# A change to a kernel

A Trainium2 kernel in raw Bass. Each change is traced through the code before it is run; then its result is given, and at the end why.

## The inputs

From the reference program:

~~~python
kernel_name = 'mk_gnn_resnorm_d2_gnn_r32_81ebd7'
~~~

The reference program's inputs, by name, type and shape:

~~~text
x: float32 [3125, 256]
src: int32 [53125]
dst: int32 [53125]
edge_attr_64: float32 [53125, 64]
edge_weight: float32 [53125]
L0_gnn_W1: float32 [256, 256]
L0_gnn_b1: float32 [256]
L0_gnn_W2: float32 [256, 256]
L0_gnn_b2: float32 [256]
L1_gnn_eps: float32 []
L1_gnn_ee_w1: float32 [64, 256]
L1_gnn_ee_b1: float32 [256]
L1_gnn_ee_w2: float32 [256, 256]
L1_gnn_ee_b2: float32 [256]
L1_gnn_w1: float32 [256, 1024]
L1_gnn_b1: float32 [1024]
L1_gnn_g1: float32 [1024]
L1_gnn_be1: float32 [1024]
L1_gnn_w2: float32 [1024, 1024]
L1_gnn_b2: float32 [1024]
L1_gnn_g2: float32 [1024]
L1_gnn_be2: float32 [1024]
L1_gnn_w3: float32 [1024, 256]
L1_gnn_b3: float32 [256]
L1_gnn_bn_g: float32 [256]
L1_gnn_bn_b: float32 [256]
~~~

## The kernel

This version passes the check below. Parts that the changes do not touch are left out, as marked.

~~~python
from contextlib import ExitStack
import concourse.bass as bass
from concourse import mybir
F32 = mybir.dt.float32
F32R = mybir.dt.float32r
I32 = mybir.dt.int32
ALU = mybir.AluOpType
ACT = mybir.ActivationFunctionType
AX_X = mybir.AxisListType.X
N, E, D, ED, H = 3125, 53125, 256, 64, 1024
P = 128
BLOCKS = -(-N // P)
TILES = E // N
LAST_ROWS = N - (BLOCKS - 1) * P
LAST_TILES = -(-E // P) - (BLOCKS - 1) * TILES
ROWS_PADDED = BLOCKS * P
EDGES_PADDED = BLOCKS * TILES * P
EDGES = [1, 4]
PAIRS = [(0, 2), (2, 2), (4, 2), (6, 2), (8, 2), (10, 2), (12, 2), (14, 2), (16, 1)]
# ... lines 20 to 26 stand in the diff
LEAD = 3
AHEAD = 4
ENDING = 3
CHUNKS = [(0, 6), (6, 6), (12, 5)]
KD = D // 128
KH = H // 128
ROWS, LOW = 33, 32
# ... lines 34 to 37 left out
def wait(eng, sem, value):
    if isinstance(value, int) and value <= 0:
        return
    eng.wait_ge(sem, value)
class Near:
    skewed = True
    def __init__(self, edge):
# ... lines 45 to 49 left out
        self.ahead = [k for k in range(LAST_PAIRS, NP) if PAIRS[k][0] + PAIRS[k][1] <= TILES - edge]
    def sum_inc(self, p, c):
        if isinstance(p, int) and p == 1 and c in self.ahead:
            return 0
        if isinstance(p, int) and p == 1 and c == LAST_PAIRS - 1:
# ... lines 55 to 68 left out
    def row_free(self, p, k):
# ... lines 70 to 73 left out
        if PAIRS[k][0] + PAIRS[k][1] <= TILES - self.edge:
            return 0 if p == 1 and k >= LAST_PAIRS else SUMS * (p - 1) + k + 1
# ... lines 76 to 106 left out
def has_pair(b, k):
    return exists(b) and (k < LAST_PAIRS or not is_last(b))
def near_sum_steps(b):
    first = 1 if isinstance(b, int) and b == 0 else 0
    last = LAST_PAIRS if is_last(b) else SUMS
# ... lines 112 to 114 left out
def near_inc(b, c):
    if isinstance(b, int) and b == 0 and c == 1:
        return 2
    if is_last(b) and c == LAST_PAIRS - 1:
# ... lines 119 to 122 left out
def sum_steps_at(p):
    first = 1 if isinstance(p, int) and p == 1 else 0
    last = LAST_PAIRS if isinstance(p, int) and p == 0 else SUMS
    return [c for c in range(first, last)]
def sum_inc_at(p, c):
    if isinstance(p, int) and p == 1 and c == 1:
        return 2
    if isinstance(p, int) and p == 0 and c == LAST_PAIRS - 1:
        return SUMS - c
    return 1
def gnn_program(nc, x, xT, src, dst, weight, attrT, w1T, w2T, bias01, bias02, eps_in, ee_w1, ee_b1row, ee_b1,
# ... lines 134 to 137 left out
    table_dram = nc.dram_tensor("table_dram", (ROWS_PADDED + 1, 2 * D), F32).ap()
    with ExitStack() as keep:
        def sb(name, shape, dt, ctx=keep):
            return ctx.enter_context(nc.sbuf_tensor(name, shape, dt))
        def psum(name, shape, ctx):
            return ctx.enter_context(nc.psum_tensor(name, shape, F32))
        def sem(name, ctx=keep):
# ... lines 145 to 151 stand in the diff
        early_src = sb("early_src", [P, TILES], F32)
        early_idx = sb("early_idx", [P, TILES], I32)
        w_in = sem("w_in")
        eps_t = sb("eps_t", [P, 1], F32)
        ln_eps = sb("ln_eps", [P, 1], F32)
        with ExitStack() as ca:
            def sa(name, shape, dt):
                return sb(name, shape, dt, ca)
            def ma(name):
                return sem(name)
            oh = sb("oh", [P, OH_SLOTS, P], F32R)
            res = sb("res", [P, D], F32)
            weights_base = nc.sbuf_base
            w1_raw = sa("w1_raw", [128, KD, H], F32)
            w2_raw = sa("w2_raw", [128, KH, H], F32)
            w3_raw = sa("w3_raw", [128, KH, D], F32)
            attr = sa("attr", [ED + 1, TILES * P], F32)
            raw_base = nc.sbuf_base
            raw = sa("raw", [P, TILES, D], F32)
            msg_base = nc.sbuf_base
# ... lines 172 to 188 stand in the diff
            idx = [sa(f"idx{c}", [P, m], I32) for c, (_, m) in enumerate(CHUNKS)]
            bad_sum = sa("bad_sum", [P, len(EDGES)], F32)
# ... lines 191 to 204 stand in the diff
            eb2 = sa("eb2", [P, D], F32)
            eps_raw = sa("eps_raw", [P, 1], F32)
            warm = sa("warm", [P, 1], F32)
            xs = sa("xs", [P, D], F32)
            xr = sa("xr", [P, D], F32)
            xTb = sa("xTb", [128, KD, P], F32)
            s_r = sa("s_r", [P, 2 * D], F32)
# ... lines 212 to 223 stand in the diff
            hb = [sa(f"hb{n}", [P, D], F32) for n in range(2)]
            ps_sum = [psum(f"ps_sum{n}", [P, 512], ca) for n in range(2)]
            ps_e = [psum(f"ps_e{n}", [P, 512], ca) for n in range(3)]
            ps_t = psum("ps_t", [128, 512], ca)
            ps_d = psum("ps_d", [P, 512], ca)
            ps_w = psum("ps_w", [P, 512], ca)
            consts = ma("consts")
            edges_in = ma("edges_in")
            src_in, weight_in, we1_in = ma("src_in"), ma("weight_in"), ma("we1_in")
            idx_ready = [ma(f"idx_ready{c}") for c in range(3)]
            attr_in = [ma(f"attr_in{c}") for c in range(3)]
            gathered = [ma(f"gathered{j}") for j in range(TILES)]
            issued = ma("issued")
            xs_in, xr_in, xT_in = ma("xs_in"), ma("xr_in"), ma("xT_in")
            xr_last_in, xT_read = ma("xr_last_in"), ma("xT_read")
            pool_ready = ma("pool_ready")
            ones_row = ma("ones_row")
            prep = ma("prep")
            bad_ready, bad_total, level_ready = ma("bad_ready"), ma("bad_total"), ma("level_ready")
            rel_ready = ma("rel_ready")
            bias0_ready = ma("bias0_ready")
            edge_net = ma("edge_net")
            high = ma("high")
            message = ma("message")
            oh_ready = ma("oh_ready")
            summed = ma("summed")
            s_ready = ma("s_ready")
            s_turned = ma("s_turned")
            sT_ready = ma("sT_ready")
            dense = ma("dense")
            edge_dense = ma("edge_dense")
            dd = ma("dd")
            da = ma("da")
            dd_end = [ma(f"dd_end{n}") for n in range(ENDING)]
            da_end = [ma(f"da_end{n}") for n in range(ENDING)]
            x1_stored, hb_stored = ma("x1_stored"), ma("hb_stored")
            table_stored = ma("table_stored")
            zero_made, zero_stored = ma("zero_made"), ma("zero_stored")
# ... lines 262 to 268 stand in the diff
            N_CONST = 16 * 14
            def ending(b):
                return isinstance(b, int) and b >= BLOCKS - ENDING
            def dd_of(b):
                return (dd_end[b - (BLOCKS - ENDING)], 0) if ending(b) else (dd, DD * b)
            def da_of(b):
                return (da_end[b - (BLOCKS - ENDING)], 0) if ending(b) else (da, DA * b)
            def after(eng, counter, b, n):
                made, at = counter(b)
                if exists(b):
                    wait(eng, made, at + n)
            def edge_bank(b):
                return ps_e[b - (BLOCKS - 3)] if isinstance(b, int) and b >= BLOCKS - 2 else ps_w
            def x1_at(b, par):
                return raw[:, 0, :] if is_last(b) else x1[par]
            def table_at(b, par):
                return last_table if is_last(b) else table[par]
# ... lines 286 to 291 left out
            def rows(ap, b):
                return ap[bass.ds(b * P, P), :]
# ... lines 294 to 309 left out
        with ExitStack() as cb:
            def s2(name, shape, dt):
                return sb(name, shape, dt, cb)
            def m2(name):
                return sem(name)
            def place(address):
                assert nc.sbuf_base <= address
                if nc.sbuf_base < address:
                    s2(f"unused{address}", [P, (address - nc.sbuf_base) // 4], F32)
                assert nc.sbuf_base == address
            assert nc.sbuf_base == weights_base
            w1_low = s2("w1_low", [128, KD, H], F32R)
            w2_low = s2("w2_low", [128, KH, H], F32R)
            w3_low = s2("w3_low", [128, KH, D], F32R)
            w1_high = s2("w1_high", [128, KD, H], F32R)
            a1 = s2("a1", [128, 2, KH, P], F32R)
            zero2 = s2("zero2", [P, P], F32)
            place(raw_base + 8 * 4 * D)
            bias = s2("bias", [P, 2 * H + D], F32)
            place(msg_base)
            w2_high = s2("w2_high", [128, KH, H], F32R)
            place(msg_base + 8 * 16 * D)
            grow = s2("grow", [P, TILES, 2 * D], F32R)
            hT = s2("hT", [128, 2, KD * P], F32R)
            place(spare_base)
            bng, bnb = s2("bng", [P, D], F32), s2("bnb", [P, D], F32)
# ... lines 336 to 358 stand in the diff
            ps_tr = psum("ps_tr", [128, 2, 512], cb)
            ps_y = psum("ps_y", [P, 512], cb)
            consts2 = m2("consts2")
# ... lines 362 to 400 left out
            pieces += [tuple(w[:, k:k + KH // 2, :] for w in (w3_raw, w3_high, w3_low)) for k in (0, KH // 2)]
# ... lines 402 to 424 left out
            def a_of(layer, p):
                if isinstance(p, int) and (layer, p) in ((0, LAST), (1, LAST - 1)):
                    return (a2, a1)[layer]
                return (a1, a2)[layer]
# ... lines 429 to 432 left out
        def _(sp):
# ... lines 434 to 445 left out
            for row in (0, LOW):
                sp.dma_start(b0_raw[row:row + 1, 0, :], bias01).then_inc(consts, 16)
                sp.dma_start(b0_raw[row:row + 1, 1, :], bias02).then_inc(consts, 16)
# ... lines 449 to 459 left out
            def load_w3(k):
                sp.dma_start(w3_raw[:, bass.ds(k * KH // 2, KH // 2), :], piece(m_w3, k, H // 2))\
                  .then_inc(w_in, 16)
            def load_near_attr(q, c):
                wait(sp, edge_net, NP * (q - 1) + 3 * c + 3)
                load_attr(q, c)
            def load_xs(b):
                wait(sp, s_ready, b)
                sp.nop(nofuse=True)
                sp.dma_start(xs[:, :], rows(x, b)).then_inc(xs_in, 16)
            def load_xT(b):
                wait(sp, xT_read, b)
                sp.nop(nofuse=True)
                sp.dma_start(xTb[:, :, :], xT[:, :, bass.ds(b * P, P)]).then_inc(xT_in, 16)
            def load_xr(b):
                after(sp, dd_of, b - 1, X_READ)
                sp.nop(nofuse=True)
                sp.dma_start(xr[:, :], rows(x, b)).then_inc(xr_in, 16)
            def store_table(b, par):
                wait(sp, table_stored, 16 * b)
                sp.nop(nofuse=True)
                wait(sp, x1_stored, 16 * b)
                sp.nop(nofuse=True)
                put_table(b, par)
            def put_table(b, par):
                after(sp, dd_of, b, TABLE_MADE)
                sp.nop(nofuse=True)
                sp.dma_start(rows(table_dram, b),
                             table_at(b, par)[:, :, :].rearrange("p a d -> p (a d)").bitcast(F32))\
                  .then_inc(table_stored, 16)
                sp.dma_start(rows(x1_dram, b), x1_at(b, par)[:, :]).then_inc(x1_stored, 16)
            def store_hb(b, par):
                wait(sp, hb_stored, 16 * b)
                sp.nop(nofuse=True)
                after(sp, dd_of, b, HB_MADE)
                sp.nop(nofuse=True)
                sp.dma_start(rows(hbase_dram, b), hb[par][:, :]).then_inc(hb_stored, 16)
# ... lines 497 to 503 left out
            def second_stage():
                def load_hb(p, b):
                    wait(sp, h_ready, p)
                    sp.nop(nofuse=True)
                    sp.dma_start(hbx[:, :], rows(hbase_dram, b)).then_inc(hb_in, 16)
                def load_x1(p, b):
                    wait(sp, fin, FIN * (p - 1) + X1_READ)
                    sp.nop(nofuse=True)
                    sp.dma_start(x1f[:, :], rows(x1_dram, b)).then_inc(x1_in, 16)
                def store(p, b):
# ... lines 514 to 517 left out
                    else:
                        sp.dma_start(rows(out, b), res[:, :]).then_inc(out_stored, 16)
                def load_bias(layer):
                    source, width = ((m_b1, H), (m_b2, H), (m_b3, D))[layer]
                    sp.dma_start(bias[:, layer * H:layer * H + width], source).then_inc(bias_in[layer], 16)
# ... lines 523 to 535 left out
                def near():
# ... lines 537 to 543 left out
                    sp.dma_start(hbx[:, :], rows(x1_dram, block_at(LAST))).then_inc(x1_last_in, 16)
# ... lines 545 to 562 left out
            with sp.If(lvl > 0):
# ... lines 564 to 566 left out
                for b in range(BLOCKS - ABSENT_BLOCKS, BLOCKS):
                    sp.dma_start(rows(table_dram, b), s_r[:, :]).then_inc(zero_stored, 16)
                sp.dma_start(table_dram[ZERO_ROW:ZERO_ROW + 1, :], s_r[0:1, :]).then_inc(zero_stored, 16)
# ... lines 570 to 585 left out
                        load(k)
                sp.dma_start(res[:, :], rows(x, BLOCKS - 1)).then_inc(xr_last_in, 16)
                load_xs(BLOCKS - 1)
                load_xT(BLOCKS - 1)
# ... lines 590 to 596 stand in the diff
                store_table(BLOCKS - 2, 1)
                put_table(BLOCKS - 1, 0)
                load_bias(1)
                store_hb(BLOCKS - 2, 1)
# ... lines 601 to 603 left out
            with sp.Else():
                sp.wait_ge(prep, 3)
                sp.dma_start(table_dram[ZERO_ROW:ZERO_ROW + 1, :].rearrange("r (k n) -> (r k) n", n=P),
# ... lines 607 to 615 left out
                def general_block(b):
# ... lines 617 to 619 left out
                    with sp.Fori(0, BLOCKS) as n:
                        for c in range(3):
                            sp.wait_ge(message, NP * (b * BLOCKS + n) + 3 * c + 3)
                            load_attr(n, c)
                    store(b, 0)
                general_block(0)
                with sp.Fori(1, BLOCKS) as b:
                    general_block(b)
                second_general()
# ... lines 629 to 635 stand in the diff
            pool.wait_ge(src_in, 16)
            def stage_idx(n, c):
                j0, m = CHUNKS[c]
                pool.tensor_copy(idx[c][:, :], src_all[:, tile_cols(n, j0, m)]).then_inc(idx_ready[c], 1)
            def gather_chunk(q, c):
# ... lines 641 to 643 left out
                for j in range(j0, j0 + m):
                    if j % 2 == 0:
                        pool.wait_ge(message, NP * q + j // 2 + 1)
# ... lines 647 to 659 left out
            def near_gathers(q):
                for j in range(LAST_TILES if is_last(q) else TILES):
                    if j % 2 == 0:
                        pool.wait_ge(message, NP * (q - 1) + j // 2 + 1)
# ... lines 664 to 674 left out
            def general_program():
                for j in range(TILES):
                    pool.wait_ge(gathered[j], 16)
                def general_block(b):
                    with pool.Fori(0, BLOCKS) as n:
                        q = b * BLOCKS + n
                        for c in range(3):
                            pool.wait_ge(message, NP * q + 3 * c + 3)
# ... lines 683 to 688 left out
            def second_stage():
# ... lines 690 to 692 left out
                def gather_chunk(path, q, c):
# ... lines 694 to 696 left out
                    for j in range(j0, j0 + m):
                        if j % 2 == 0:
                            wait(pool, sum_done, path.slot_free(q, j // 2))
                            pool.nop(nofuse=True)
                        pool.indirect_dma_start(
                            out=grow[:, j, :].bitcast(F32), out_offset=None, in_=table_dram,
                            in_offset=bass.IndirectOffsetOnAxis(ap=idx2[c][:, j - j0:j - j0 + 1], axis=0),
                        ).then_inc(got[j], 16)
                def row_gather(path, p, b, j):
# ... lines 706 to 708 left out
                    pool.indirect_dma_start(
                        out=grow[:, j, :].bitcast(F32), out_offset=None, in_=table_dram,
# ... lines 711 to 713 left out
                def early_gathers(path, p):
                    for b, j in early_tiles(path, p):
                        if b == LAST:
                            pool.wait_ge(summed, SUMS * (LAST - 1) + LAST_PAIRS + j // 4 + 1)
                        elif b == LAST - 1:
                            pool.wait_ge(summed, SUMS * LAST + 1)
                        else:
                            pool.wait_ge(summed, SUMS * (LAST - 1) + LAST_PAIRS + j // 4 + 1)
                        pool.nop(nofuse=True)
                        n = early_column(path, b, j)
                        pool.indirect_dma_start(
                            out=grow[:, j, :].bitcast(F32), out_offset=None, in_=table_dram,
                            in_offset=bass.IndirectOffsetOnAxis(ap=early_idx[:, n:n + 1], axis=0),
                        ).then_inc(got[j], 16)
                def near_program(path):
                    last = BLOCKS - 1
                    pool.wait_ge(early_ready, 6)
                    pool.wait_ge(zero_stored, 16 * (ABSENT_BLOCKS + 1))
                    pool.wait_ge(table_stored, 16 * (BLOCKS - ABSENT_BLOCKS))
                    early_gathers(path, 0)
                    early_gathers(path, 1)
                    pool.wait_ge(table_stored, 16 * BLOCKS)
# ... lines 736 to 742 left out
                def general_program():
                    pool.wait_ge(zero_stored, 16)
                    pool.wait_ge(table_stored, 16 * BLOCKS)
# ... lines 746 to 760 left out
        def _(pe):
# ... lines 762 to 768 left out
            def edge_layer(q, k, start=0):
                j0, m = PAIRS[k]
                pe.wait_ge(attr_in[k // 3], 16 * (q + 1 + (1 if start else 0)))
                wait(pe, message, start + NP * q + k - 2)
# ... lines 773 to 781 left out
            def near_step(path, b, c, bank):
                _, j0, m = path.steps[c]
                first, last = near_sum_steps(b)[0], near_sum_steps(b)[-1]
                if c == first:
                    wait(pe, s_ready, b - 1)
                pe.wait_ge(oh_ready, SUMS * b + c + 1)
                if 2 <= c <= NP - 1:
                    pe.wait_ge(message, NP * b + c + 1)
                elif c == 1:
                    pe.wait_ge(message, NP * b + 2)
                elif c == SUMS - 1:
                    pe.wait_ge(message, NP * (b + 1) + (path.edge + 1) // 2)
# ... lines 794 to 797 left out
            def turn(b):
                pe.wait_ge(s_ready, b + 1)
                wait(pe, sT_ready, b)
# ... lines 801 to 803 left out
            def count(acc, first, end, n, opens, closes):
                pe.wait_ge(source_ready, n + 1)
                pe.wait_ge(target_ready, n + 1)
                for a in range(first, end):
                    mm = pe.matmul(acc[:, (a - first) * P:(a - first + 1) * P], source_oh[:, a * P:(a + 1) * P],
                                   target_oh[:, :], start=opens, stop=closes, skip_group_check=True)
                return mm
            def products(b, part, tile=None):
                k = part % KD
                if part < KD:
# ... lines 814 to 816 left out
                    if k == 0:
                        after(pe, dd_of, b - 1, 1)
                        if tile is not None:
                            count(ps_d[:, D:2 * D], 0, 2, *tile).then_inc(counted, 1)
# ... lines 821 to 832 left out
                else:
                    if k == 0 and edge_bank(b) is ps_w:
                        after(pe, dd_of, b - 1, HB_MADE)
                    elif k == 0:
# ... lines 837 to 843 stand in the diff
                    if k == KD - 1:
                        mm.then_inc(edge_dense, 1)
            def near_block(path, b, bank):
# ... lines 847 to 889 left out
            def general_program():
# ... lines 891 to 894 left out
                def general_block(b):
                    wait(pe, s_ready, b)
# ... lines 897 to 900 left out
                    with pe.Fori(0, BLOCKS) as n:
                        q = b * BLOCKS + n
                        for k, (j0, m) in enumerate(PAIRS):
                            edge_layer(q, k, NP)
                            pe.wait_ge(oh_ready, NP * q + k + 1)
                            pe.wait_ge(message, NP * (q + 1) + k + 1)
# ... lines 907 to 914 left out
                    general_block(b)
            def second_stage():
                def add_absent(p):
# ... lines 918 to 925 stand in the diff
                            continue
                        for half in range(2):
                            mm = pe.matmul(ps_s[:, 0:D], counts[p][:, n * P:(n + 1) * P],
                                           row[:, half * D:(half + 1) * D], start=False,
                                           stop=n == ABSENT_BLOCKS - 1 and half == 1, skip_group_check=True)
                    mm.then_inc(absent_added, 1)
                def copy_highs(first, end):
                    for m in range(first, end):
                        piece_at, half = half_of(m)
                        pe.wait_ge(w_high, piece_at + 1)
                        wait(pe, w_ready, half_bank_free(m))
# ... lines 937 to 940 left out
                def enter(made):
                    pe.wait_ge(*made)
                    pe.wait_ge(prep2, 3)
                    for bank in [ps_z[layer][:, n, :] for layer in range(2) for n in range(2)] + [ps_y[:, :]]:
                        for half in range(2):
                            mm = pe.matmul(bank[:, half * D:(half + 1) * D], zero2[:, :], lane[:, 0:D], start=half == 0,
# ... lines 947 to 951 left out
                def first_step(path, c):
# ... lines 953 to 963 left out
                    else:
                        mm.then_inc(sum_done, SUMS - LAST_PAIRS)
                def near_step(path, p, c):
# ... lines 967 to 970 left out
                    if c == first:
                        wait(pe, h_ready, p)
# ... lines 973 to 979 left out
                def turn_h(path, b):
                    pe.wait_ge(h_ready, b + 1)
                    wait(pe, relu_out[0 if path.skewed else 1], 2 * b)
# ... lines 983 to 1027 left out
                def layer3(b, half):
# ... lines 1029 to 1031 left out
                    for k in range(half * KH // 2, (half + 1) * KH // 2):
                        mm = three(ps_y[:, 0:D], [a_of(1, b)[:, a, k, :] for a in range(2)],
                                   [w[:, k, :] for w in (w3_high, w3_low)], k == KH - 1)
                    if half == 1:
                        mm.then_inc(y_done, 1)
                def turn_z(path, layer, b, half, free=None):
                    if free:
                        pe.wait_ge(relu_out[free[0]], 2 * free[1] + half + 1)
                    elif layer == 0:
                        pe.wait_ge(hT_ready, b + 1)
                        wait(pe, relu_out[1], 2 * (b - 1) + half + 1)
# ... lines 1043 to 1047 left out
                    for c in range(4):
                        k = 4 * half + c
                        mm = pe.transpose(ps_tr[:, half, c * P:(c + 1) * P], zn[:, k * 128:(k + 1) * 128],
# ... lines 1051 to 1058 left out
                def first_block(path):
# ... lines 1060 to 1064 left out
                    pe.wait_ge(dd_end[-1], DD)
# ... lines 1066 to 1138 left out
                def last_blocks(path):
# ... lines 1140 to 1158 left out
                    for quarter in range(4):
                        pe.wait_ge(a_ready[1], 2 * LAST + quarter + 1)
                        for k in range(2 * quarter, 2 * quarter + 2):
                            mm = three(ps_y[:, 0:D], [a2[:, a, k, :] for a in range(2)],
                                       [w[:, k, :] for w in (w3_high, w3_low)], k == KH - 1)
# ... lines 1164 to 1172 left out
                def general_program():
                    enter((dd, DD * BLOCKS))
                    pe.wait_ge(w_ready, N_SPLIT)
                    pe.matmul(ps_s[:, 0:D], zero2[:, :], lane[:, 0:D], start=True, stop=True,
                              skip_group_check=True).then_inc(sum_done, NP)
                    def general_block(b):
                        wait(pe, h_ready, b)
                        pe.matmul(ps_s[:, 0:D], zero2[:, :], lane[:, 0:D], start=True, stop=False,
                                  skip_group_check=True)
                        pe.matmul(ps_s[:, D:2 * D], zero2[:, :], lane[:, 0:D], start=False, stop=False,
# ... lines 1183 to 1215 left out
        def _(act):
# ... lines 1217 to 1221 left out
            def weight_highs(first, end):
                for whole, high_part, _ in pieces[first:end]:
                    act.activation(high_part, whole, ACT.Copy).then_inc(w_high, 1)
            def highs(path, q, n, k):
                j0, m = PAIRS[k]
                wait(act, summed, path.slot_free(q, k))
                for j in range(j0, j0 + m):
                    act.wait_ge(gathered[j], 16 * (q + (2 if path is General else 1)))
                    act.activation(msg[:, j, 0, 0:D], raw[:, j, :], ACT.Copy,
# ... lines 1231 to 1235 left out
            def turned(b):
                act.wait_ge(s_turned, b + 1)
                wait(act, edge_dense, b)
                act.activation(sT[:, :], ps_t[:, 0:4 * P], ACT.Copy).then_inc(sT_ready, 1)
            def leak(b):
                act.wait_ge(dense, b + 1)
                after(act, dd_of, b - 1, 1)
                act.activation(ol[:, :], ps_d[:, 0:D], ACT.Copy, scale=SLOPE).then_inc(da_of(b)[0], 1)
            def norm(b):
                made, at = da_of(b)
                after(act, dd_of, b, 1)
                act.activation(sq[:, :], o[:, :], ACT.Square, accum_out=st[:, 0:1]).then_inc(made, 1)
                act.wait_ge(made, at + 2)
                act.activation(st[:, 1:2], st[:, 0:1], ACT.Sqrt).then_inc(made, 1)
            def deviation(b):
                after(act, dd_of, b, 6)
                act.activation(st[:, 5:6], st[:, 4:5], ACT.Sqrt, bias=ln_eps[:, :]).then_inc(da_of(b)[0], 1)
# ... lines 1253 to 1275 stand in the diff
            rel_columns = rel[:, :, :].rearrange("p b j -> p (b j)")
            def near_block(path, b, par):
                n = b - FIRST_COUNT
                done = counted_tile(path, n - 1) if 1 <= n <= TILES else (0, False, False)
                for s in range(NP):
                    q, k = (b, s + LEAD) if s + LEAD < NP else (b + 1, s + LEAD - NP)
                    if has_pair(q, k) and not (is_last(q) and k >= LEAD - 1):
                        highs(path, q, q, k)
                    if exists(b - 2) and s == 0:
                        norm(b - 2)
# ... lines 1286 to 1299 stand in the diff
                        act.wait_ge(dense, b)
                        act.activation(counts[done[0]][:, 0:2 * P], ps_d[:, D:2 * D], ACT.Copy)\
                           .then_inc(counts_copied, 1)
                    if exists(b - 1) and s == 7:
                        leak(b - 1)
            def near_program(path):
# ... lines 1306 to 1314 left out
                act.wait_ge(counted, TILES)
                act.activation(ident_r[:, :], ident[:, :], ACT.Copy).then_inc(prep2, 3)
                turned(before)
                act.wait_ge(w_in, 16 * (KD + KH + 2))
                act.wait_ge(edge_net, NP * last + LAST_PAIRS)
# ... lines 1320 to 1348 left out
            def second_stage():
# ... lines 1350 to 1354 left out
                def open_z(layer, b, n):
                    wait(act, zn_ready[layer][n], b)
                    at = layer * H + n * 512
                    act.activation(ps_z[layer][:, n, :], bias[:, at:at + 512], ACT.Copy)\
                       .then_inc(z_open[layer][n], 1)
                def open_y(b):
                    wait(act, fin, FIN * (b - 1) + 1)
                    act.activation(ps_y[:, 0:D], bias[:, 2 * H:2 * H + D], ACT.Copy).then_inc(y_open, 1)
                def h_high(b):
                    act.wait_ge(h_turned, b + 1)
                    wait(act, z_done[0], 2 * b)
                    act.activation(hT[:, 0, :], ps_tr[:, 0, 0:KD * P], ACT.Copy).then_inc(hT_high, 1)
# ... lines 1367 to 1370 left out
                def normalize(layer, b, free=None):
# ... lines 1372 to 1374 left out
                    elif layer == 0:
                        wait(act, turned2[1], 2 * b)
                    else:
                        act.wait_ge(turned2[0], 2 * (b + 1))
                    act.activation(zn[:, 0:512], z_of(layer, b)[:, 0, :], ACT.Identity,
                                   bias=mv[layer][:, 4:5], scale=mv[layer][:, 3:4]).then_inc(zn_ready[layer][0], 1)
                def relu(layer, b, half):
                    gg, bb = ((g1, be1), (g2, be2))[layer]
                    if half == 0:
                        wait(act, a_ready[layer], 2 * b)
                    act.wait_ge(turned2[layer], 2 * b + half + 1)
                    for c in range(4):
                        k = 4 * half + c
                        ins = act.activation(aF[layer][:, k, :], ps_tr[:, half, c * P:(c + 1) * P], ACT.Relu,
# ... lines 1389 to 1443 left out
                def last_relu():
                    def high_quarter(quarter):
                        ks = slice(2 * quarter, 2 * quarter + 2)
                        act.wait_ge(relu_out[1], 2 * LAST + quarter + 1)
                        act.activation(a2[:, 0, ks, :], aF[1][:, ks, :], ACT.Copy).then_inc(last_high, 1)
# ... lines 1449 to 1460 left out
                def open_last(n):
                    act.wait_ge(zn_ready[0][n], BLOCKS)
                    at = H + n * 512
                    act.activation(z_of(1, LAST)[:, n, :], bias[:, at:at + 512], ACT.Copy).then_inc(z_open[1][n], 1)
# ... lines 1465 to 1486 left out
                def first_block():
# ... lines 1488 to 1507 left out
                    act.wait_ge(absent_added, 2)
# ... lines 1509 to 1548 left out
        def _(dve):
# ... lines 1550 to 1582 left out
            def constants():
# ... lines 1584 to 1587 left out
                dve.memset(lane_ones[:, :], 1.0).then_inc(prep, 1)
# ... lines 1589 to 1592 left out
                dve.tensor_copy(ones0[:, :], lane_ones[:, :]).then_inc(prep, 1)
                for row in (0, LOW):
                    dve.tensor_copy(bias0[row:row + 1, :], b0_sum[row:row + 1, :]).then_inc(prep, 1)
                    dve.tensor_copy(bias1[row:row + 1, :], eb2[row:row + 1, :]).then_inc(prep, 1)
# ... lines 1597 to 1603 left out
            def near_oh(path, b, c, half=None):
# ... lines 1605 to 1608 left out
                if half != 1:
                    wait(dve, summed, SUMS * (b - 1) + c + 1)
# ... lines 1611 to 1620 left out
            def low_edge(k):
                j0, m = PAIRS[k]
                dve.scalar_tensor_tensor(msg[:, j0:j0 + m, 1, D:2 * D],
                                         ps_e[k % 3][:, 0:m * D].rearrange("p (j d) -> p j d", d=D), 0.0,
                                         msg[:, j0:j0 + m, 0, D:2 * D].bitcast(F32), ALU.max, ALU.subtract)\
                   .then_inc(message, 1)
            def take_s(b, steps, bank):
                dve.wait_ge(summed, steps)
                dve.wait_ge(xs_in, 16 * (b + 1))
                wait(dve, s_turned, b)
                dve.scalar_tensor_tensor(s_r[:, 0:D], xs[:, :], 1.0, ps_sum[bank][:, 0:D], ALU.add, ALU.mult)
                dve.tensor_tensor(s_r[:, D:2 * D], ps_sum[bank][:, D:2 * D], r0[:, :], ALU.add).then_inc(s_ready, 1)
            def tail(b, n, par, lag=1):
# ... lines 1634 to 1663 left out
                elif n == 8:
                    dve.wait_ge(made, at + 7)
                    if not is_last(b):
                        wait(dve, x1_stored, 16 * (b - lag))
                        wait(dve, table_stored, 16 * (b - lag))
# ... lines 1669 to 1677 left out
                else:
                    dve.wait_ge(made, at + 8)
                    dve.wait_ge(edge_dense, b + 1)
                    wait(dve, hb_stored, 16 * (b - lag))
# ... lines 1682 to 1742 left out
            def near_program(path):
# ... lines 1744 to 1754 left out
                dve.wait_ge(zero_stored, 16 * (ABSENT_BLOCKS + 1))
# ... lines 1756 to 1795 left out
            def general_program():
                constants()
                dve.memset(bad[0:1, 0:1, 0:1, 0:1], 0.0).then_inc(message, NP)
# ... lines 1799 to 1819 left out
            def second_stage():
# ... lines 1821 to 1841 left out
                def near_oh(path, p, group):
# ... lines 1843 to 1845 left out
                    wait(dve, sum_done, SUMS * (p - 1) + steps[-1] + 1)
# ... lines 1847 to 1851 left out
                def take_h(b, steps, loaded):
                    dve.wait_ge(sum_done, steps)
                    wait(dve, hb_in, 16 * loaded)
                    wait(dve, h_turned, b)
                    if isinstance(loaded, int) and loaded == 0:
                        dve.wait_ge(absent_added, 1)
                        dve.wait_ge(dd_end[-1], DD)
                        dve.tensor_tensor(h[:, :], ps_s[:, 0:D], hb[LAST % 2][:, :], ALU.add).then_inc(h_ready, 1)
                        return
                    dve.tensor_tensor(h[:, :], ps_s[:, 0:D], hbx[:, :], ALU.add).then_inc(h_half, 1)
# ... lines 1862 to 1881 left out
                def normalize(layer, b, free=None):
                    if free:
                        dve.wait_ge(turned2[free[0]], 2 * (free[1] + 1))
                    elif layer == 0:
                        wait(dve, turned2[1], 2 * b)
# ... lines 1887 to 1891 left out
                def split(layer, b, half):
# ... lines 1893 to 1900 left out
                    elif layer == 0:
                        wait(dve, z_done[1], 2 * b)
                    else:
                        wait(dve, y_done, b)
                    ks = slice(4 * half, 4 * half + 4)
                    dve.wait_ge(relu_out[layer], 2 * b + half + 1)
                    dve.tensor_copy(a[:, 0, ks, :], aF[layer][:, ks, :]).then_inc(split_high[layer], 1)
# ... lines 1908 to 1910 left out
                def last_split(quarter):
                    ks = slice(2 * quarter, 2 * quarter + 2)
                    if quarter < 2:
                        dve.wait_ge(z_done[1], 2 * BLOCKS)
                        dve.wait_ge(relu_out[1], 2 * LAST + quarter + 1)
                        dve.tensor_copy(a2[:, 0, ks, :], aF[1][:, ks, :]).then_inc(split_high[1], 1)
# ... lines 1917 to 1948 left out
                def finish3(b):
                    dve.wait_ge(fstd, 2 * b + 2)
                    step(b, 10, dve.reciprocal(fm[:, 7:8], fm[:, 3:4]))
                    wait(dve, out_stored, 16 * b)
# ... lines 1953 to 2171 left out
~~~

## The check

Each version is built for the chip and then run in the instruction-level simulator with its race detector on. The run must end, and the outputs must be finite and agree with the reference within bounds. A version can fail by a data race, a semaphore race, a deadlock, NaN or inf, wrong values, a read of memory that it has not written, or a refusal by the build. The simulator fills memory that was never written with NaN and refuses most reads of bytes that still belong to an earlier tile. The race detector takes semaphore waits and drains, with what follows from them, as order. Queue order serves between TensorE's matmuls and transposes, except in the row-tile case below; on another engine it does not order a compute instruction's write after an earlier compute instruction's read, whatever the distance. It also counts as data races, when nothing orders them, two engines on one PSUM bank and 32-partition quadrant, reads included; two matmuls from different row tiles of one tiling mode into one bank and quadrant; and two Pool instructions in which different Q7 cores both read or both write the same 16 partitions, the cores being counted from each operand's start partition. A wait on an engine's compute instruction covers its earlier compute instructions. Most reads of SBUF or PSUM bytes last written under another tensor's name are refused, padding included.

## Change 1, to the kernel above

~~~diff
--- before.py
+++ after.py
@@ -20,7 +20,7 @@
 NP = len(PAIRS)
 LAST_PAIRS = LAST_TILES // 2
 FIRST_COUNT = 2
-ABSENT_BLOCKS = 3
+ABSENT_BLOCKS = 4
 ABSENT = (BLOCKS - ABSENT_BLOCKS) * P
 ZERO_ROW = ROWS_PADDED
 assert LAST_TILES % 2 == 0
@@ -145,7 +145,7 @@
             return ctx.enter_context(nc.semaphore(name))
         dst_f = sb("dst_f", [P, BLOCKS, TILES], F32)
         rel = sb("rel", [P, BLOCKS, TILES], F32)
-        lane = sb("lane", [P, 3 * P], F32)
+        lane = sb("lane", [P, ABSENT_BLOCKS * P], F32)
         level = sb("level", [1, 1], I32)
         src_all = sb("src_all", [P, BLOCKS * TILES], I32)
         ident = sb("ident", [P, P], F32)
@@ -172,17 +172,21 @@
             msg = sa("msg", [P, TILES, 2, 2 * D], F32R)
             spare_base = nc.sbuf_base
             with ExitStack() as ci:
+                b0_raw = sb("b0_raw", [ROWS, 2, D], F32, ci)
+                b0_sum = sb("b0_sum", [ROWS, D], F32, ci)
+                lane_ones = sb("lane_ones", [128, P], F32, ci)
                 dst_i = sb("dst_i", [P, BLOCKS, TILES], I32, ci)
                 base = sb("base", [P, BLOCKS * TILES], F32, ci)
                 bad = sb("bad", [P, len(EDGES), BLOCKS, TILES], F32, ci)
                 spare_end = nc.sbuf_base
             assert nc.sbuf_base == spare_base
-            squares = sa("squares", [P, 3 * P], F32)
-            source_oh = sa("source_oh", [P, 3 * P], F32R)
+            squares = sa("squares", [P, ABSENT_BLOCKS * P], F32)
+            source_oh = sa("source_oh", [P, ABSENT_BLOCKS * P], F32R)
             target_oh = sa("target_oh", [P, P], F32R)
             counts_base = nc.sbuf_base
             counts = [sa(f"counts{p}", [P, ABSENT_BLOCKS * P], F32R) for p in range(2)]
             early_far, early_gap = sa("early_far", [P, TILES], F32), sa("early_gap", [P, TILES], F32)
+            sq = sa("sq", [P, D], F32)
             if nc.sbuf_base < spare_end:
                 sa("spare", [P, (spare_end - nc.sbuf_base) // 4], F32)
             w_sb = sa("w_sb", [P, BLOCKS * TILES], F32)
@@ -191,14 +195,11 @@
             holds = sa("holds", [1, len(EDGES)], F32)
             ones_c = sa("ones_c", [P, 1], F32)
             zero_oh = sa("zero_oh", [P, P], F32)
-            b0_raw = sa("b0_raw", [ROWS, 2, D], F32)
             we1 = sa("we1", [ED + 1, D], F32)
             w1T_sb = sa("w1T_sb", [128, KD, D], F32)
             w2T_sb = sa("w2T_sb", [128, KD, D], F32)
             we2 = sa("we2", [128, KD, D], F32)
-            b0_sum = sa("b0_sum", [ROWS, D], F32)
             bias0 = sa("bias0", [128, D], F32R)
-            lane_ones = sa("lane_ones", [128, P], F32)
             ones0 = sa("ones0", [128, P], F32R)
             eb1 = sa("eb1", [P, D], F32)
             r0 = sa("r0", [P, D], F32)
@@ -212,12 +213,12 @@
             sT = sa("sT", [128, 4 * P], F32)
             o = sa("o", [P, D], F32)
             ol = sa("ol", [P, D], F32)
-            sq = sa("sq", [P, D], F32)
             st = sa("st", [P, 8], F32)
             bn6 = sa("bn6", [P, 6], F32)
             y = sa("y", [P, D], F32)
             tb = sa("tb", [P, D], F32)
             bias1 = sa("bias1", [128, D], F32R)
+            sa("spare1", [P, 96], F32)
             stores_base = nc.sbuf_base
             x1 = [sa(f"x1_{n}", [P, D], F32) for n in range(2)]
             table = [sa(f"table{n}", [P, 2, D], F32R) for n in range(2)]
@@ -262,7 +263,7 @@
             early_ready, source_ready = ma("early_ready"), ma("source_ready")
             target_ready, squared = ma("target_ready"), ma("squared")
             counted, counts_copied = ma("counted"), ma("counts_copied")
-            absent_added = ma("absent_added")
+            row_in, absent_added = ma("row_in"), ma("absent_added")
             DD = 11
             DA = 5
             X_READ, TABLE_MADE, HB_MADE = 4, 10, 11
@@ -336,23 +337,24 @@
             g1, be1 = s2("g1", [128, KH], F32), s2("be1", [128, KH], F32)
             g2, be2 = s2("g2", [128, KH], F32), s2("be2", [128, KH], F32)
             ident_r = s2("ident_r", [P, P], F32R)
-            place(counts_base)
-            t = s2("t", [P, D], F32)
-            v = s2("v", [P, D], F32)
-            x1f = s2("x1f", [P, D], F32)
-            w3_high = s2("w3_high", [128, KH, D], F32R)
-            last_table = w3_high[:, 0:2, :]
-            aF1 = s2("aF1", [128, KH, P], F32)
-            a2 = s2("a2", [128, 2, KH, P], F32R)
-            aF = [s2("aF0", [128, KH, P], F32), aF1]
-            zn = s2("zn", [P, H], F32)
-            hbx = s2("hbx", [P, D], F32)
             h = s2("h", [P, D], F32)
             idx2 = [s2(f"idx2_{c}", [P, m], I32) for c, (_, m) in enumerate(CHUNKS)]
             bs = [s2(f"bs{n}", [P, 2, 6], F32) for n in range(2)]
             mv = [s2(f"mv{n}", [P, 8], F32) for n in range(2)]
             fs = s2("fs", [P, 6], F32)
             fm = s2("fm", [P, 8], F32)
+            place(counts_base)
+            t = s2("t", [P, D], F32)
+            v = s2("v", [P, D], F32)
+            x1f = s2("x1f", [P, D], F32)
+            w3_high = s2("w3_high", [128, KH, D], F32R)
+            last_table = w3_high[:, 1:3, :]
+            far_row = w3_high[:, 3:5, :].rearrange("p a d -> p (a d)")
+            aF1 = s2("aF1", [128, KH, P], F32)
+            a2 = s2("a2", [128, 2, KH, P], F32R)
+            aF = [s2("aF0", [128, KH, P], F32), aF1]
+            zn = s2("zn", [P, H], F32)
+            hbx = s2("hbx", [P, D], F32)
             assert nc.sbuf_base <= stores_base
             ps_s = psum("ps_s", [P, 512], cb)
             ps_z = [psum(f"ps_z{n}", [P, 2, 512], cb) for n in range(2)]
@@ -590,7 +592,9 @@
                 load_xr(BLOCKS - 2)
                 sp.wait_ge(counted, TILES)
                 load_consts()
-                sp.wait_ge(message, NP * (BLOCKS - 1))
+                sp.wait_ge(message, NP * (BLOCKS - 1) + LAST_PAIRS)
+                sp.wait_ge(table_stored, 16 * (BLOCKS - ABSENT_BLOCKS + 1))
+                sp.dma_start(far_row.bitcast(F32), rows(table_dram, BLOCKS - ABSENT_BLOCKS)).then_inc(row_in, 16)
                 load_bias(0)
                 store_table(BLOCKS - 3, 0)
                 store_hb(BLOCKS - 3, 0)
@@ -629,7 +633,7 @@
             sp.wait_ge(out_stored, 16 * BLOCKS)
         @block.gpsimd
         def _(pool):
-            pool.iota(lane[:, :], [[1, 3 * P]], base=-P, channel_multiplier=0,
+            pool.iota(lane[:, :], [[1, ABSENT_BLOCKS * P]], base=-P, channel_multiplier=0,
                       allow_small_or_imprecise_dtypes=True).then_inc(pool_ready, 1)
             pool.iota(base[:, :], [[P, BLOCKS], [0, TILES]], base=0, channel_multiplier=0,
                       allow_small_or_imprecise_dtypes=True).then_inc(pool_ready, 1)
@@ -837,7 +841,7 @@
                         pe.wait_ge(message, NP * (BLOCKS - 1) + b - (BLOCKS - 3) + 1)
                     if k == 0:
                         if tile is not None:
-                            count(ps_w[:, D:D + P], 2, 3, *tile)
+                            count(ps_w[:, D:2 * D], 2, 4, *tile)
                         pe.matmul(edge_bank(b)[:, 0:D], ones0[:, :], bias1[:, :], start=True, stop=False)
                     mm = pe.matmul(edge_bank(b)[:, 0:D], sT[:, (KD + k) * P:(KD + k + 1) * P], we2[:, k, :],
                                    start=False, stop=(k == KD - 1))
@@ -918,8 +922,12 @@
                     pe.wait_ge(counts_copied, 4)
                     for n in range(ABSENT_BLOCKS):
                         b = BLOCKS - ABSENT_BLOCKS + n
-                        pe.wait_ge(dd_end[n], TABLE_MADE)
-                        row = table_at(b, b % 2)[:, :, :].rearrange("p a d -> p (a d)")
+                        if ending(b):
+                            pe.wait_ge(dd_of(b)[0], TABLE_MADE)
+                            row = table_at(b, b % 2)[:, :, :].rearrange("p a d -> p (a d)")
+                        else:
+                            pe.wait_ge(row_in, 16)
+                            row = far_row
                         if p == 1:
                             mm = pe.matmul(ps_s[:, :], counts[p][:, n * P:(n + 1) * P], row, start=False, stop=False,
                                            skip_group_check=True)
@@ -1253,23 +1261,25 @@
             def table_high(b, par):
                 after(act, dd_of, b, 9)
                 act.activation(table_at(b, par)[:, 0, :], tb[:, :], ACT.Copy).then_inc(da_of(b)[0], 1)
-            def source_one_hot(path, n):
+            def source_distance(path, n):
                 b, j = counted_tile(path, n)[3:]
                 at = early_column(path, b, j)
                 if n == 0:
                     act.wait_ge(early_ready, 7)
-                wait(act, counted, n)
                 act.activation(squares[:, :], lane[:, :], ACT.Square, bias=early_src[:, at:at + 1], scale=-1.0)\
                    .then_inc(squared, 1)
+            def source_one_hot(n):
+                wait(act, counted, n)
                 act.wait_ge(squared, 2 * n + 1)
                 act.activation(source_oh[:, :], squares[:, :], ACT.Relu, bias=ones_c[:, :], scale=-1.0)\
                    .then_inc(source_ready, 1)
-            def target_one_hot(path, n):
+            def target_distance(path, n):
                 b, j = counted_tile(path, n)[3:]
                 span = -1 if b == BLOCKS - 2 else 0
                 act.wait_ge(source_ready, n + 1)
                 act.activation(squares[:, 0:P], lane[:, (1 - span) * P:(2 - span) * P], ACT.Square,
                                bias=rel_columns[:, b * TILES + j:b * TILES + j + 1], scale=-1.0).then_inc(squared, 1)
+            def target_one_hot(n):
                 act.wait_ge(squared, 2 * n + 2)
                 act.activation(target_oh[:, :], squares[:, 0:P], ACT.Relu, bias=ones_c[:, :], scale=-1.0)\
                    .then_inc(target_ready, 1)
@@ -1286,14 +1296,18 @@
                     if exists(b - 1) and s == 3:
                         turned(b - 1)
                     if done[2] and s == 3:
-                        act.activation(counts[done[0]][:, 2 * P:3 * P], ps_w[:, D:D + P], ACT.Copy)\
+                        act.activation(counts[done[0]][:, 2 * P:4 * P], ps_w[:, D:2 * D], ACT.Copy)\
                            .then_inc(counts_copied, 1)
-                    if 0 <= n < TILES and s == 6:
-                        source_one_hot(path, n)
-                    if 0 <= n < TILES and s == 8:
-                        target_one_hot(path, n)
+                    if 1 <= n <= TILES and s == 1:
+                        target_one_hot(n - 1)
                     if exists(b - 2) and s == 4:
                         deviation(b - 2)
+                    if 0 <= n < TILES and s == 4:
+                        source_distance(path, n)
+                    if 0 <= n < TILES and s == 6:
+                        source_one_hot(n)
+                    if 0 <= n < TILES and s == 8:
+                        target_distance(path, n)
                     if exists(b - 2) and s == 7:
                         table_high(b - 2, par)
                     if done[2] and s == 7:
~~~

### Trace

**Step 1, the diff in order.**
- `ABSENT_BLOCKS` 3→4: `ABSENT` becomes 21·128 = 2688.
- `lane`, `squares`, `source_oh`, and each `counts`: four blocks wide. The `lane` iota is widened.
- `b0_raw`, `b0_sum`, `lane_ones` move into the short-lived scope at `spare_base`; `sq` moves behind `early_gap`; `spare1` is added.
- Semaphore `row_in` is new.
- `h`, `idx2`, `bs`, `mv`, `fs`, `fm` move below `counts_base`. `last_table` becomes `w3_high[:, 1:3]`, `far_row` is `w3_high[:, 3:5]`.
- SP waits for `message` 220 and `table_stored` 352, then loads `far_row`.
- PE counts two blocks in `ps_w[:, D:2*D]`; `add_absent` takes its first row from `far_row`.
- ACT one-hot steps are split and rescheduled; the `ps_w` copy doubles.

**Step 2, constants.** BLOCKS = 25, TILES = 17, LAST_TILES = 8, LAST_PAIRS = 4, NP = 9. The `lane` values run from -128 to 383. The target slice is `lane[:, 2P:3P]` or `[P:2P]`, still 128.. or 0... The source match needs `early_src` = src - ABSENT - P. The lines that form `early_src` are left out; `ABSENT` itself is derived from the constant.

**Step 3, space.** Bytes from `counts_base`, rounding each tensor up to 32. `spare_end` is 2048+1024+512+1728+1728+3424 = 10464 past `spare_base`. `counts_base` is 2048+2048+512 = 4608 past it. So `counts` is 0..4096, the early pair ends at 4288, `sq` at 5312, the spare at 5856, `w_sb` at 7584, `idx` at 7680, `ones_c` at 7776, `zero_oh` at 8288. Continuing to `bias1` gives 32480, and `spare1` makes `stores_base` 32864. The overlay is 3072+8192+4096+8192+4096+4096+1024 = 32768, so the assert holds by 96 bytes. Without rounding, `stores_base` would be 32588 and the assert would fail. The rounding is not printed; the odd size of `spare1` suits the rounded sum.

**Step 4, small tensors below `counts_base`.** 2048 + 128 + 512 + 1024 + 96 + 128 + 64 + 32 + 32 = 4064, under 4608. They lie over `squares` and `source_oh`, which are dead once `counted` is 17. The constants load follows `sp.wait_ge(counted, TILES)`, `ident_r` follows the same wait, and `h` and the statistics come after the final stores, which SP issues behind that wait.

**Step 5, initial tensors over `squares` and `source_oh`.** Does ACT overwrite `b0_raw` or `lane_ones` while they are still read? The printed readers are DVE copies in `constants()`. The first `squares` write waits `early_ready` 7. The printed lines do not show every increment of it, but `sq` is covered by `after(act, dd_of, b, 1)`, a later DVE instruction.

**Step 6, `last_table`.** It is 4096..6144, exactly past `counts`, over the early pair, `sq` and some `w_sb`. The last `sq` write is `norm(24)`. Its increment feeds the DVE chain, and `table_high` waits `after(act, dd_of, b, 9)`. The DVE half also follows the ACT increments. Keeping it at 0:2 would have struck `counts`; the new slice avoids this.

**Step 7, `far_row`.** It is 6144..8192, over the end of `w_sb`, `idx`, `bad_sum`, `holds`, `ones_c` and most of `zero_oh`. `message` 220 = 9·24+4 is the last pair's message, so every `highs` that scales by `w_sb` has finished. `ones_c` ends with target one-hot 16, which `counted` 17 covers. `zero_oh` has no printed near-path reader; its uses are among left-out lines. `w3_high` is later filled by ACT; `act.wait_ge(absent_added, 2)` guards the PE reads.

**Step 8, does the new SP wait deadlock?** `put_table(24)` stands later and itself needs block 24's messages; the attribute loads must therefore be issued earlier, since the printed lines from the `res` load through it contain none. `table_stored` 352 needs block 21's store. `store_table(22)` already waits 16·22, and only the row load and `load_bias(0)` lie between, so that store was issued earlier. Does DVE need store 22 before message 220? `tail(23)` asks for 16·22 only. No cycle shows.

**Step 9, the row itself.** 22 full stores were issued, so 352 is exact, and the row read follows completion. The Trainium skill says that the full semaphore count is what shows the data landed. Block 21's own slot `table[1]` is reused by 23, which is why a reload is needed. PE waits `row_in` 16; blocks 22..24 map to `dd_end[0..2]`. The DMA writes through a `bitcast(F32)` as `grow` does, under the name `w3_high`.

**Step 10, zero rows.** Five stores give 16·5, and Pool and DVE waits use `ABSENT_BLOCKS + 1`. Pool waits 16·21 real blocks.

**Step 11, PSUM.** `ps_w[:, D:2*D]` stays inside the 2 KiB bank. The Trainium skill states that `first_mm` clears bits across the bank. Does the second `start=opens` harm the first? The following `ones0` matmul with `start=True` clears the same bits anyway, so the extra matmul adds no new clearing. `ps_d` holds the same two-matmul form, and the prior values are known to be accepted.

**Step 12, ACT reuse of `squares`.** `wait(act, counted, n)` has left the distance step. Source distance n at s=4 overwrites what target one-hot n-1 read at s=1, and queue order does not serve. Between them is `turned(b - 1)`, waiting `s_turned` and `edge_dense`. The closing `ps_w` copy at s=3 of the same block relies on these waits for tile n-1's count, and `count` waits `target_ready`. So the s=1 read is ordered. `source_oh` keeps its `counted` wait; target distance waits `source_ready`.

**Step 13, later target one-hot.** Could PE stall on it while ACT needs PE? Edge products of b-2 wait `HB_MADE` of b-3, which puts them near the start of block b. ACT before s=1 needs `highs` of pairs 3 and 4, whose slots free with steps of block b-1, and `norm(b-2)`. PE's placement is left out, so a cycle is possible but not shown.

**Step 14, weighing.** No certain fault appears. The riskiest new access is the `far_row` load, closed by the `message` 220 and `counted` waits. The open places are PE's placement, `zero_oh` and the 96-byte margin. The forecast is a pass.

Verdict before the run: it passes the check (chance of passing: 66 in 100).

### Result

The version passed the check.

## Why change 1 passed

A near version failed with a data race:

~~~text
RaceCondition: Single-core race (core 0)
READ(table_dram) without proper synchronization with prior op WRITE(table_dram) that updates table_stored to 352, but this READ only waited on table_stored >= 336. Both are SDMA packets (numbered per (queue, engine) ring, over the whole run, in the order their producers registered them): prior is packets on HWDGE queue of SP (qSPDynamicHW) engines 0,1,2,3,4,5,6,7,8,9,10,11,12,13,14,15 (#244 on engine 0); current is packets on HWDGE queue of SP (qSPDynamicHW) engines 0,1,2,3,4,5,6,7,8,9,10,11,12,13,14,15 (#257 on engine 0): same ring (engine 0), but no packet from #244 up to (not including) #25 [cut]
[cut]
~~~

From that version to this one:

~~~diff
--- before.py
+++ after.py
@@ -594,4 +594,5 @@
                 load_consts()
                 sp.wait_ge(message, NP * (BLOCKS - 1) + LAST_PAIRS)
+                sp.wait_ge(table_stored, 16 * (BLOCKS - ABSENT_BLOCKS + 1))
                 sp.dma_start(far_row.bitcast(F32), rows(table_dram, BLOCKS - ABSENT_BLOCKS)).then_inc(row_in, 16)
                 load_bias(0)
~~~

The place most easily broken is the new load `rows(table_dram, BLOCKS - ABSENT_BLOCKS)`. It reads block 21 of `table_dram`, and `store_table` wrote that block earlier on SP's own queue.

The store of block 21 is the 22nd, so it lifts `table_stored` to 352. Before issuing it, SP had waited only for 16·21 = 336. The added line waits for 16·(25 − 4 + 1) = 352, the full increment of exactly that store.

The near version lacks only this line. Its message says the same: a write that updates `table_stored` to 352, and a read that "only waited on table_stored >= 336". It also notes "same ring (engine 0)". The message does not name the block; the arithmetic makes it block 21.

The deciding rule stands on the Trainium skill's DMA page: two DMAs through one engine or queue are not ordered, and a dependent DMA must wait for the first one's completion semaphore. `store_table(BLOCKS - 3, 0)` waits for 352 too, but only after the load has been issued.

The waits on `message` 220 and `counted` cover something else: earlier readers of the SBUF bytes under `far_row`. Whether the near version would read stale rows on a chip was not run; the skill says such a read can.

The trace in hindsight. The forecast was right. Step 9 decided it: "352 is exact, and the row read follows completion" closes the DRAM read.

Step 14 is false where it calls the load "closed by the `message` 220 and `counted` waits". Those protect the destination in SBUF; the near version kept both and raced. The wait for 352 closes it.

Step 4's "come after the final stores" has no printed wait behind it for the first `h`. That write waits for `absent_added` 1 and `dd_end[-1]` 11, and `absent_added` leads through `row_in` to `counted`.

Steps 3, 5, 7 and 13 rested partly on unprinted rounding or left-out lines. Step 11 leaned on "prior values". The pass settles the space margin, `zero_oh` and the possible cycle for the build and simulator only.

To carry over. When a change adds a DMA that reads back DRAM written earlier on the same queue, compute the completion count of the exact store that wrote those rows and find a wait for it before the load. Waits that free the load's destination need not order its source.
